# A change to a kernel

A Trainium2 kernel in raw Bass. Each change is traced through the code before it is run; then its result is given, and at the end why.

## The inputs

From the reference program:

~~~python
kernel_name = 'mk_cond_resid_d2_seqx_r8_168db9'
~~~

The reference program's inputs, by name, type and shape:

~~~text
x: float32 [16, 128, 128]
fside_Bx8_0: float32 [16, 8]
condB_sharedgateprob: float32 [16]
itok_B_0_8: int32 [16]
L0_cond_Wg: float32 [8, 128, 512]
L0_cond_Wu: float32 [8, 128, 512]
L0_cond_Wd: float32 [8, 512, 128]
L0_cond_Sg: float32 [128, 512]
L0_cond_Su: float32 [128, 512]
L0_cond_Sd: float32 [512, 128]
L1_cond_W1: float32 [10, 128, 32]
L1_cond_b1: float32 [10, 32]
L1_cond_W2: float32 [10, 32, 128]
L1_cond_b2: float32 [10, 128]
L1_cond_gamma: float32 [10, 128]
L1_cond_beta: float32 [10, 128]
~~~

## The kernel

This version passes the check below.

~~~python
from contextlib import ExitStack
import concourse.bass as bass
from concourse import mybir
P = 128
B, S, D = 16, 128, 128
NE, F = 9, 512
CHUNKS = F // P
TILES = 4
BATCHES = B // TILES
N = BATCHES * S
A = 32
LANGS = 10
LAG = 3
LN_EPS = 1e-5
WARM_UP = 9
W_COLS = 3 * F
GX_SLOTS = 3
W_SCALE = 64.0
X_SCALE = 8.0
H_SCALE = 32.0
HIDDEN_RESCALE = H_SCALE / (W_SCALE * X_SCALE)
OUT_RESCALE = 1.0 / (W_SCALE * H_SCALE)
F32 = mybir.dt.float32
F16 = mybir.dt.float16
I32 = mybir.dt.int32
ALU = mybir.AluOpType
ACT = mybir.ActivationFunctionType
GROUPS = [(t, e) for e in range(NE) for t in (0, 1)] + [(2, e) for e in range(NE)] + [(3, e) for e in range(NE)]
STEPS = [(t, e, f) for t, e in GROUPS for f in range(CHUNKS)]
LAST = len(STEPS) - 1
DOWN_STEP = {t: max(n for n, (u, _, _) in enumerate(STEPS) if u == t) + LAG for t in range(TILES)}
JOB_AT = [DOWN_STEP[0] + 1, DOWN_STEP[0] + 21, DOWN_STEP[2] + 1]
GX_AT = {}
for g in range(2, len(GROUPS)):
    for q in range(BATCHES):
        GX_AT.setdefault(max(CHUNKS * (g - 1) - 1 + q, 0), []).append((g, q))
GX_AT[1] = [(1, 0), (1, 1)]
GX_AT[2] = [(1, 2), (1, 3)]
W_AT = {2 * CHUNKS * e + s: (e + 1, third) for e in range(NE - 1) for third, s in enumerate((2, 4, 6))}
def build(nc, xT, weights, gates, language, w1, w2b2, b1, affine, out):
    with ExitStack() as ctx:
        def sb(name, shape, dt):
            return ctx.enter_context(nc.sbuf_tensor(name, shape, dt))
        def bank(name):
            return ctx.enter_context(nc.psum_tensor(name, [P, N], F32))
        def sem(name):
            return ctx.enter_context(nc.semaphore(name))
        x_full = sb("x_full", [P, TILES * N], F32)
        x_hi = sb("x_hi", [P, TILES * N], F16)
        x_lo = sb("x_lo", [P, TILES * N], F16)
        gx_hi = sb("gx_hi", [P, GX_SLOTS * N], F16)
        gx_lo = sb("gx_lo", [P, GX_SLOTS * N], F16)
        w_full = sb("w_full", [P, NE * W_COLS], F32)
        w_hi = sb("w_hi", [P, NE * W_COLS], F16)
        w_lo = sb("w_lo", [P, NE * W_COLS], F16)
        warm = sb("warm", [P, F], F16)
        gates_in = sb("gates_in", [P, B * NE], F32)
        rest = sb("rest", [P, B], F32)
        coef = sb("coef", [P, NE * B], F32)
        silu = sb("silu", [P, 2 * N], F32)
        hidden = sb("hidden", [P, 2 * N], F32)
        h_hi = sb("h_hi", [P, CHUNKS * N], F16)
        h_lo = sb("h_lo", [P, CHUNKS * N], F16)
        ident = sb("ident", [P, P], F32)
        ids = sb("ids", [1, B], I32)
        w1_sb = sb("w1_sb", [P, BATCHES * A], F32)
        w2b2_sb = sb("w2b2_sb", [A + 1, BATCHES * D], F32)
        b1_sb = sb("b1_sb", [A, BATCHES], F32)
        affine_sb = sb("affine_sb", [P, B * 2 * D], F32)
        x2T = sb("x2T", [P, N], F32)
        adapt_h = sb("adapt_h", [A + 1, N], F32)
        x2 = sb("x2", [P, N], F32)
        x2_beta = sb("x2_beta", [P, N], F32)
        y = sb("y", [P, N], F32)
        scaled = sb("scaled", [P, N], F32)
        result = sb("result", [P, TILES * N], F32)
        stats = sb("stats", [P, BATCHES * 6], F32)
        mean_sum = sb("mean_sum", [P, BATCHES], F32)
        mean_diff = sb("mean_diff", [P, BATCHES], F32)
        dev_sum = sb("dev_sum", [P, BATCHES], F32)
        between = sb("between", [P, BATCHES], F32)
        mean = sb("mean", [P, BATCHES], F32)
        var_eps = sb("var_eps", [P, BATCHES], F32)
        rstd = sb("rstd", [P, BATCHES], F32)
        minus_half = sb("minus_half", [P, BATCHES], F32)
        gate_ps = [bank("gate_ps0"), bank("gate_ps1")]
        up_ps = [bank("up_ps0"), bank("up_ps1")]
        moe_ps = [bank("moe_ps0"), bank("moe_ps1")]
        adapt_ps = bank("adapt_ps")
        x2_ps = bank("x2_ps")
        back_ps = adapt_ps
        last_tile = TILES - 1
        last_moe_ps = moe_ps[last_tile % 2]
        tail_in_ps = [adapt_ps, moe_ps[0], x2_ps, last_moe_ps]
        tail_y_ps = gate_ps + up_ps
        gates_loaded = sem("gates_loaded")
        ids_loaded = sem("ids_loaded")
        x_loaded = [sem(f"x_loaded{t}") for t in range(TILES)]
        w0_loaded = [sem(f"w0_loaded{i}") for i in range(3)]
        w_loaded = [sem(f"w_loaded{e}") for e in range(1, NE)]
        adapter_loaded = sem("adapter_loaded")
        affine_loaded = sem("affine_loaded")
        stored = sem("stored")
        warm_ready = sem("warm_ready")
        coef_ready = sem("coef_ready")
        rest_ready = sem("rest_ready")
        x_hi_ready = sem("x_hi_ready")
        x_lo_ready = sem("x_lo_ready")
        x_rest_hi_ready = sem("x_rest_hi_ready")
        x_rest_ready = sem("x_rest_ready")
        w_hi_ready = sem("w_hi_ready")
        w_lo_ready = sem("w_lo_ready")
        gx_hi_ready = sem("gx_hi_ready")
        gx_lo_ready = sem("gx_lo_ready")
        gate_done = sem("gate_done")
        up_done = sem("up_done")
        down_done = sem("down_done")
        silu_ready = sem("silu_ready")
        hidden_ready = sem("hidden_ready")
        h_hi_ready = sem("h_hi_ready")
        h_lo_ready = sem("h_lo_ready")
        ident_zeroed = sem("ident_zeroed")
        consts_ready = sem("consts_ready")
        ones_ready = sem("ones_ready")
        x2T_ready = sem("x2T_ready")
        adapt_done = sem("adapt_done")
        x2_transposed = sem("x2_transposed")
        adapt_h_ready = sem("adapt_h_ready")
        x2_ready = sem("x2_ready")
        back_done = sem("back_done")
        y_ready = sem("y_ready")
        stats_ready = sem("stats_ready")
        halves_ready = sem("halves_ready")
        between_ready = sem("between_ready")
        mean_ready = sem("mean_ready")
        var_eps_ready = sem("var_eps_ready")
        rstd_ready = sem("rstd_ready")
        x2_beta_ready = sem("x2_beta_ready")
        scaled_ready = sem("scaled_ready")
        result_ready = sem("result_ready")
        def cols(tensor, index, width, rows=P):
            return tensor[0:rows, index * width:(index + 1) * width]
        def expert_w(tensor, e, third, f):
            return cols(tensor, (e * 3 + third) * CHUNKS + f, P)
        def gx_part(tensor, g, q):
            return cols(tensor, (g % GX_SLOTS) * BATCHES + q, S)
        gx_order = [(0, q) for q in range(BATCHES)] + [gq for n in sorted(GX_AT) for gq in GX_AT[n]]
        gx_count = {gq: i + 1 for i, gq in enumerate(gx_order)}
        block = ctx.enter_context(nc.Block())
        @block.sync
        def _(sp):
            sp.dma_start(cols(x_full, 0, N), xT[0]).then_inc(x_loaded[0], 16)
            for third in range(2):
                sp.dma_start(cols(w_full, third, F), weights[0, :, third * F:(third + 1) * F]).then_inc(w0_loaded[third], 16)
            sp.dma_start(cols(x_full, 1, N), xT[1]).then_inc(x_loaded[1], 16)
            sp.dma_start(cols(w_full, 2, F), weights[0, :, 2 * F:]).then_inc(w0_loaded[2], 16)
            for e in range(1, NE):
                sp.dma_start(cols(w_full, e, W_COLS), weights[e]).then_inc(w_loaded[e - 1], 16)
                if e in (2, 3):
                    sp.dma_start(cols(x_full, e, N), xT[e]).then_inc(x_loaded[e], 16)
            sp.wait_ge(ids_loaded, 16)
            def load_adapter(t):
                for q in range(BATCHES):
                    lang = sp.value_load(ids[0:1, t * BATCHES + q:t * BATCHES + q + 1], min_val=0, max_val=LANGS - 1)
                    one = bass.ds(lang, 1)
                    sp.dma_start(cols(w1_sb, q, A), w1[one].rearrange("l h a -> (l h) a")).then_inc(adapter_loaded, 16)
                    sp.dma_start(cols(w2b2_sb, q, D, A + 1),
                                 w2b2[one].rearrange("l a h -> (l a) h")).then_inc(adapter_loaded, 16)
                    sp.dma_start(b1_sb[:, q:q + 1], b1[one].rearrange("l a o -> (l a) o")).then_inc(adapter_loaded, 16)
            load_adapter(0)
            for b in range(B):
                lang = sp.value_load(ids[0:1, b:b + 1], min_val=0, max_val=LANGS - 1)
                sp.dma_start(cols(affine_sb, b, 2 * D),
                             affine[bass.ds(lang, 1)].to_broadcast([P, 2 * D])).then_inc(affine_loaded, 16)
            for t in range(TILES - 1):
                sp.wait_ge(back_done, t + 1)
                load_adapter(t + 1)
                sp.wait_ge(result_ready, BATCHES * (t + 1))
                sp.dma_start(out[t].rearrange("s b h -> s (b h)"), cols(result, t, N)).then_inc(stored, 16)
            sp.wait_ge(result_ready, BATCHES * last_tile + BATCHES // 2)
            sp.dma_start(out[last_tile, :, 0:BATCHES // 2].rearrange("s b h -> s (b h)"),
                         cols(result, 2 * last_tile, N // 2)).then_inc(stored, 16)
            sp.wait_ge(stored, 16 * (TILES - 1 + 2))
        @block.tensor
        def _(pe):
            def gate(n):
                t, e, f = STEPS[n]
                hi, lo, psum = expert_w(w_hi, e, 0, f), expert_w(w_lo, e, 0, f), gate_ps[n % 2][:, :]
                if f == 0 and t == 0:
                    pe.wait_ge(w_hi_ready, 3 * e + 1)
                if n > 1:
                    pe.wait_ge(silu_ready, n - 1)
                if n == 0:
                    pe.wait_ge(x_hi_ready, 1)
                nc.tensor.matmul(psum, hi, cols(x_hi, t, N), start=True, stop=False)
                if n == 0:
                    pe.wait_ge(x_lo_ready, 1)
                nc.tensor.matmul(psum, hi, cols(x_lo, t, N), start=False, stop=False)
                if f == 0 and t == 0:
                    pe.wait_ge(w_lo_ready, 3 * e + 1)
                nc.tensor.matmul(psum, lo, cols(x_hi, t, N), start=False, stop=True).then_inc(gate_done, 1)
            def up(n):
                t, e, f = STEPS[n]
                g = n // CHUNKS
                hi, lo, psum = expert_w(w_hi, e, 1, f), expert_w(w_lo, e, 1, f), up_ps[n % 2][:, :]
                if f == 0 and t == 0:
                    pe.wait_ge(w_hi_ready, 3 * e + 2)
                if f == 0:
                    pe.wait_ge(gx_hi_ready, gx_count[g, BATCHES - 1])
                if n > 1:
                    pe.wait_ge(hidden_ready, n - 1)
                nc.tensor.matmul(psum, hi, cols(gx_hi, g % GX_SLOTS, N), start=True, stop=False)
                if f == 0:
                    pe.wait_ge(gx_lo_ready, gx_count[g, BATCHES - 1])
                nc.tensor.matmul(psum, hi, cols(gx_lo, g % GX_SLOTS, N), start=False, stop=False)
                if f == 0 and t == 0:
                    pe.wait_ge(w_lo_ready, 3 * e + 2)
                nc.tensor.matmul(psum, lo, cols(gx_hi, g % GX_SLOTS, N), start=False, stop=True).then_inc(up_done, 1)
            def down(n):
                t, e, f = STEPS[n]
                hi, lo, psum = expert_w(w_hi, e, 2, f), expert_w(w_lo, e, 2, f), moe_ps[t % 2][:, :]
                if f == 0 and t == 0:
                    pe.wait_ge(w_lo_ready, 3 * e + 3)
                if f == 0 and e == 0 and t > 1:
                    pe.wait_ge(x2T_ready, t - 1)
                start, stop = e == 0 and f == 0, e == NE - 1 and f == CHUNKS - 1
                pe.wait_ge(h_hi_ready, n + 1)
                nc.tensor.matmul(psum, hi, cols(h_hi, f, N), start=start, stop=False)
                nc.tensor.matmul(psum, lo, cols(h_hi, f, N), start=False, stop=False)
                pe.wait_ge(h_lo_ready, n + 1)
                nc.tensor.matmul(psum, hi, cols(h_lo, f, N), start=False, stop=stop).then_inc(down_done, 1)
            def adapter_in(t):
                pe.wait_ge(x2T_ready, t + 1)
                pe.wait_ge(adapter_loaded, 16 * 3 * BATCHES * (t + 1))
                if t > 0:
                    pe.wait_ge(y_ready, BATCHES * t)
                    pe.wait_ge(x2_ready, t)
                for q in range(BATCHES):
                    last = nc.tensor.matmul(cols(adapt_ps, q, S, A), cols(w1_sb, q, A), cols(x2T, q, S),
                                            start=True, stop=True)
                last.then_inc(adapt_done, 1)
                pe.wait_ge(consts_ready, 1)
                for q in range(BATCHES):
                    last = nc.tensor.transpose(cols(x2_ps, q, S), cols(x2T, q, S), ident[:, :])
                last.then_inc(x2_transposed, 1)
            def adapter_back(t):
                pe.wait_ge(adapt_h_ready, BATCHES * (t + 1))
                for q in range(BATCHES):
                    last = nc.tensor.matmul(cols(back_ps, q, S), cols(adapt_h, q, S, A + 1),
                                            cols(w2b2_sb, q, D, A + 1), start=True, stop=True)
                last.then_inc(back_done, 1)
            pe.wait_ge(warm_ready, 1)
            for _ in range(WARM_UP):
                nc.tensor.matmul(moe_ps[0][:, :], warm[:, 0:P], warm[:, :], start=True, stop=True)
            gate(0)
            gate(1)
            for n in range(LAST + 1):
                t, e, f = STEPS[n]
                if f == 0 and n < 2 * CHUNKS * NE and t == 1 and e == 0 or f == 0 and n >= 2 * CHUNKS * NE and e == 0:
                    pe.wait_ge(x_rest_ready, t)
                if n > 1:
                    gate(n)
                up(n)
                if n >= LAG:
                    down(n - LAG)
                for job, at in enumerate(JOB_AT):
                    if n == at + 1:
                        adapter_in(job)
                    if n == at + 4:
                        adapter_back(job)
            for n in range(LAST + 1 - LAG, LAST + 1):
                down(n)
            pe.wait_ge(adapter_loaded, 16 * 3 * BATCHES * TILES)
            for q in range(BATCHES):
                pe.wait_ge(x2T_ready, last_tile + q + 1)
                nc.tensor.matmul(tail_in_ps[q][0:A, 0:S], cols(w1_sb, q, A), cols(x2T, q, S),
                                 start=True, stop=True).then_inc(adapt_done, 1)
            for q in range(BATCHES):
                nc.tensor.matmul(tail_y_ps[q][:, 0:D], cols(x2T, q, S), ident[:, :], start=True, stop=False,
                                 is_transpose=True)
                pe.wait_ge(adapt_h_ready, BATCHES * last_tile + q + 1)
                nc.tensor.matmul(tail_y_ps[q][:, 0:D], cols(adapt_h, q, S, A + 1), cols(w2b2_sb, q, D, A + 1),
                                 start=False, stop=True).then_inc(back_done, 1)
            pe.wait_ge(affine_loaded, 16 * B)
            for q in range(BATCHES):
                beta = slice((last_tile * BATCHES + q) * 2 * D + D, (last_tile * BATCHES + q + 1) * 2 * D)
                nc.tensor.matmul(cols(x2_ps, q, S), cols(x2T, q, S), ident[:, :], start=True, stop=False,
                                 is_transpose=True)
                last = nc.tensor.matmul(cols(x2_ps, q, S), adapt_h[A:A + 1, q * S:(q + 1) * S],
                                        affine_sb[A:A + 1, beta], start=False, stop=True)
            last.then_inc(x2_transposed, 1)
        @block.scalar
        def _(act):
            nc.scalar.preload_act_table(ACT.Silu)
            act.dma_start(gates_in[:, :], gates.to_broadcast([P, B * NE])).then_inc(gates_loaded, 16)
            act.dma_start(ids[:, :], language).then_inc(ids_loaded, 16)
            def gated_x_hi(g, q):
                t, e = GROUPS[g]
                batch = t * BATCHES + q
                if t > 0 and e == 0 and q == 0:
                    act.wait_ge(x_loaded[t], 16)
                nc.scalar.activation(gx_part(gx_hi, g, q), cols(x_full, batch, S), ACT.Copy,
                                     scale=coef[:, e * B + batch:e * B + batch + 1]).then_inc(gx_hi_ready, 1)
            def weight_hi(e, third):
                if e == 0:
                    act.wait_ge(w0_loaded[third], 16)
                elif third == 0:
                    act.wait_ge(w_loaded[e - 1], 16)
                nc.scalar.activation(cols(w_hi, 3 * e + third, F), cols(w_full, 3 * e + third, F), ACT.Copy,
                                     scale=W_SCALE).then_inc(w_hi_ready, 1)
            def silu_of(n):
                act.wait_ge(gate_done, n + 1)
                if n > 1:
                    act.wait_ge(hidden_ready, n - 1)
                nc.scalar.activation(cols(silu, n % 2, N), gate_ps[n % 2][:, :], ACT.Silu,
                                     scale=1.0 / W_SCALE).then_inc(silu_ready, 1)
            def hidden_hi(n):
                act.wait_ge(hidden_ready, n + 1)
                nc.scalar.activation(cols(h_hi, n % CHUNKS, N), cols(hidden, n % 2, N), ACT.Copy).then_inc(h_hi_ready, 1)
            def adapter_relu(t):
                act.wait_ge(adapt_done, t + 1)
                act.wait_ge(adapter_loaded, 16 * 3 * BATCHES * (t + 1))
                for q in range(BATCHES):
                    nc.scalar.activation(cols(adapt_h, q, S, A), cols(adapt_ps, q, S, A), ACT.Relu,
                                         bias=b1_sb[:, q:q + 1]).then_inc(adapt_h_ready, 1)
                act.wait_ge(x2_transposed, t + 1)
                if t > 0:
                    act.wait_ge(x2_beta_ready, t)
                    act.wait_ge(y_ready, BATCHES * t)
                nc.scalar.activation(x2[:, :], x2_ps[:, :], ACT.Copy).then_inc(x2_ready, 1)
            act.wait_ge(x_loaded[0], 16)
            nc.scalar.activation(cols(x_hi, 0, N), cols(x_full, 0, N), ACT.Copy).then_inc(x_hi_ready, 1)
            weight_hi(0, 0)
            act.wait_ge(coef_ready, 1)
            for q in range(BATCHES):
                gated_x_hi(0, q)
            weight_hi(0, 1)
            for n in range(LAST + 1):
                silu_of(n)
                if n == 0:
                    weight_hi(0, 2)
                if n > 0:
                    hidden_hi(n - 1)
                if n in W_AT:
                    weight_hi(*W_AT[n])
                for g, q in GX_AT.get(n, ()):
                    gated_x_hi(g, q)
                for job, at in enumerate(JOB_AT):
                    if n == at + 2:
                        adapter_relu(job)
            hidden_hi(LAST)
            for q in range(BATCHES):
                act.wait_ge(adapt_done, last_tile + q + 1)
                nc.scalar.activation(cols(adapt_h, q, S, A), tail_in_ps[q][0:A, 0:S], ACT.Relu,
                                     bias=b1_sb[:, q:q + 1]).then_inc(adapt_h_ready, 1)
            act.wait_ge(result_ready, BATCHES * TILES)
            act.dma_start(out[last_tile, :, BATCHES // 2:].rearrange("s b h -> s (b h)"),
                          cols(result, 2 * TILES - 1, N // 2)).then_inc(stored, 16)
        @block.vector
        def _(dve):
            def gated_x_lo(g, q):
                t, e = GROUPS[g]
                batch = t * BATCHES + q
                dve.wait_ge(gx_hi_ready, gx_count[g, q])
                nc.vector.scalar_tensor_tensor(out=gx_part(gx_lo, g, q), in0=cols(x_full, batch, S),
                                               scalar=coef[:, e * B + batch:e * B + batch + 1],
                                               in1=gx_part(gx_hi, g, q), op0=ALU.mult,
                                               op1=ALU.subtract).then_inc(gx_lo_ready, 1)
            def weight_lo(e, third):
                dve.wait_ge(w_hi_ready, 3 * e + third + 1)
                nc.vector.scalar_tensor_tensor(out=cols(w_lo, 3 * e + third, F), in0=cols(w_full, 3 * e + third, F),
                                               scalar=W_SCALE, in1=cols(w_hi, 3 * e + third, F), op0=ALU.mult,
                                               op1=ALU.subtract).then_inc(w_lo_ready, 1)
            def hidden_of(n):
                dve.wait_ge(silu_ready, n + 1)
                if n > 1:
                    dve.wait_ge(h_lo_ready, n - 1)
                dve.wait_ge(up_done, n + 1)
                nc.vector.scalar_tensor_tensor(out=cols(hidden, n % 2, N), in0=cols(silu, n % 2, N),
                                               scalar=HIDDEN_RESCALE, in1=up_ps[n % 2][:, :], op0=ALU.mult,
                                               op1=ALU.mult).then_inc(hidden_ready, 1)
            def hidden_lo(n):
                dve.wait_ge(h_hi_ready, n + 1)
                nc.vector.tensor_tensor(cols(h_lo, n % CHUNKS, N), cols(hidden, n % 2, N), cols(h_hi, n % CHUNKS, N),
                                        ALU.subtract).then_inc(h_lo_ready, 1)
            def moe_out(t):
                dve.wait_ge(down_done, DOWN_STEP[t] - LAG + 1)
                if t > 0:
                    dve.wait_ge(x2_transposed, t)
                nc.vector.scalar_tensor_tensor(out=x2T[:, :], in0=moe_ps[t % 2][:, :], scalar=OUT_RESCALE,
                                               in1=cols(x_full, t, N), op0=ALU.mult,
                                               op1=ALU.add).then_inc(x2T_ready, 1)
            def norm_stats(t, q):
                done = t * BATCHES + q + 1
                if q == 0:
                    dve.wait_ge(back_done, t + 1)
                    dve.wait_ge(x2_ready, t + 1)
                nc.vector.tensor_tensor(cols(y, q, D), cols(back_ps, q, D), cols(x2, q, D),
                                        ALU.add).then_inc(y_ready, 1)
                dve.wait_ge(y_ready, done)
                nc.vector.bn_stats(cols(stats, q, 6), cols(y, q, D)).then_inc(stats_ready, 1)
            def norm_moments(t):
                half = stats[:, :].rearrange("p (q s) -> p q s", s=6)
                mean_even, dev_even, mean_odd, dev_odd = half[:, :, 1], half[:, :, 2], half[:, :, 4], half[:, :, 5]
                dve.wait_ge(stats_ready, BATCHES * (t + 1))
                nc.vector.tensor_tensor(mean_sum[:, :], mean_even, mean_odd, ALU.add).then_inc(halves_ready, 1)
                nc.vector.tensor_tensor(mean_diff[:, :], mean_even, mean_odd, ALU.subtract).then_inc(halves_ready, 1)
                nc.vector.scalar_tensor_tensor(out=dev_sum[:, :], in0=dev_even, scalar=D * LN_EPS, in1=dev_odd,
                                               op0=ALU.add, op1=ALU.add).then_inc(halves_ready, 1)
                dve.wait_ge(halves_ready, 3 * (t + 1))
                nc.vector.tensor_scalar(mean[:, :], mean_sum[:, :], 0.5, None, ALU.mult).then_inc(mean_ready, 1)
                nc.vector.scalar_tensor_tensor(out=between[:, :], in0=mean_diff[:, :], scalar=0.25,
                                               in1=mean_diff[:, :], op0=ALU.mult,
                                               op1=ALU.mult).then_inc(between_ready, 1)
                dve.wait_ge(between_ready, t + 1)
                nc.vector.scalar_tensor_tensor(out=var_eps[:, :], in0=dev_sum[:, :], scalar=1.0 / D,
                                               in1=between[:, :], op0=ALU.mult,
                                               op1=ALU.add).then_inc(var_eps_ready, 1)
            def norm_scaled(t, q, y_q):
                gamma = cols(affine_sb, 2 * (t * BATCHES + q), D)
                nc.vector.scalar_tensor_tensor(out=cols(scaled, q, D), in0=y_q, scalar=mean[:, q:q + 1], in1=gamma,
                                               op0=ALU.subtract, op1=ALU.mult).then_inc(scaled_ready, 1)
            def norm_result(t, q, x2_beta_q):
                dve.wait_ge(rstd_ready, t + 1)
                dve.wait_ge(scaled_ready, t * BATCHES + q + 1)
                nc.vector.scalar_tensor_tensor(out=cols(result, t * BATCHES + q, D), in0=cols(scaled, q, D),
                                               scalar=rstd[:, q:q + 1], in1=x2_beta_q,
                                               op0=ALU.mult, op1=ALU.add).then_inc(result_ready, 1)
            def norm_out(t, q):
                dve.wait_ge(affine_loaded, 16 * B)
                dve.wait_ge(mean_ready, t + 1)
                norm_scaled(t, q, cols(y, q, D))
                dve.wait_ge(x2_beta_ready, t + 1)
                norm_result(t, q, cols(x2_beta, q, D))
            def job_part(t, at):
                if 5 <= at < 9:
                    norm_stats(t, at - 5)
                if at == 9:
                    norm_moments(t)
                if 11 <= at < 15:
                    norm_out(t, at - 11)
            nc.vector.memset(warm[:, :], 0.0).then_inc(warm_ready, 1)
            nc.vector.memset(adapt_h[A:A + 1, :], 1.0).then_inc(ones_ready, 1)
            dve.wait_ge(x_hi_ready, 1)
            nc.vector.tensor_tensor(cols(x_lo, 0, N), cols(x_full, 0, N), cols(x_hi, 0, N),
                                    ALU.subtract).then_inc(x_lo_ready, 1)
            weight_lo(0, 0)
            dve.wait_ge(coef_ready, 1)
            for q in range(BATCHES):
                gated_x_lo(0, q)
            weight_lo(0, 1)
            for n in range(LAST + 1):
                hidden_of(n)
                for job, at in enumerate(JOB_AT):
                    if n == at:
                        moe_out(job)
                if n == 0:
                    weight_lo(0, 2)
                if n > 0:
                    hidden_lo(n - 1)
                if n in W_AT:
                    weight_lo(*W_AT[n])
                for g, q in GX_AT.get(n, ()):
                    gated_x_lo(g, q)
                for job, at in enumerate(JOB_AT):
                    job_part(job, n - at)
            hidden_lo(LAST)
            dve.wait_ge(down_done, LAST + 1)
            for q in range(BATCHES):
                nc.vector.scalar_tensor_tensor(out=cols(x2T, q, S), in0=cols(last_moe_ps, q, S), scalar=OUT_RESCALE,
                                               in1=cols(x_full, last_tile * BATCHES + q, S), op0=ALU.mult,
                                               op1=ALU.add).then_inc(x2T_ready, 1)
            for q in range(BATCHES):
                dve.wait_ge(back_done, last_tile + q + 1)
                nc.vector.bn_stats(cols(stats, q, 6), tail_y_ps[q][:, 0:D]).then_inc(stats_ready, 1)
            norm_moments(last_tile)
            dve.wait_ge(mean_ready, TILES)
            for q in range(BATCHES):
                norm_scaled(last_tile, q, tail_y_ps[q][:, 0:D])
            dve.wait_ge(x2_transposed, TILES)
            for q in range(BATCHES):
                norm_result(last_tile, q, cols(x2_ps, q, D))
        @block.gpsimd
        def _(pool):
            pool.wait_ge(gates_loaded, 16)
            shared_in = gates_in[:, B * (NE - 1):]
            nc.gpsimd.tensor_scalar(rest[:, :], shared_in, -X_SCALE, X_SCALE, ALU.mult,
                                    ALU.add).then_inc(rest_ready, 1)
            nc.gpsimd.tensor_scalar(coef[:, (NE - 1) * B:], shared_in, X_SCALE, None, ALU.mult)
            pool.wait_ge(rest_ready, 1)
            per_expert = coef[:, 0:(NE - 1) * B].rearrange("p (e b) -> p e b", b=B)
            nc.gpsimd.tensor_tensor(per_expert, gates_in[:, 0:B * (NE - 1)].rearrange("p (b e) -> p e b", b=B),
                                    rest[:, :].rearrange("p (o b) -> p o b", o=1).to_broadcast([P, NE - 1, B]),
                                    ALU.mult).then_inc(coef_ready, 1)
            for t in range(1, TILES):
                pool.wait_ge(x_loaded[t], 16)
                nc.gpsimd.tensor_copy(cols(x_hi, t, N), cols(x_full, t, N)).then_inc(x_rest_hi_ready, 1)
                pool.wait_ge(x_rest_hi_ready, t)
                nc.gpsimd.tensor_tensor(cols(x_lo, t, N), cols(x_full, t, N), cols(x_hi, t, N),
                                        ALU.subtract).then_inc(x_rest_ready, 1)
            nc.gpsimd.memset(ident[:, :], 0.0).then_inc(ident_zeroed, 1)
            nc.gpsimd.memset(minus_half[:, :], -0.5).then_inc(ident_zeroed, 1)
            pool.wait_ge(ident_zeroed, 2)
            nc.gpsimd.affine_select(out=ident[:, :], in_=ident[:, :], compare_op=ALU.not_equal, fill=1.0, base=0,
                                    pattern=[[-1, P]], channel_multiplier=1).then_inc(consts_ready, 1)
            affine_v = affine_sb[:, :].rearrange("p (q two h) -> p q two h", two=2, h=D)
            x2_v = x2[:, :].rearrange("p (q h) -> p q h", h=D)
            x2_beta_v = x2_beta[:, :].rearrange("p (q h) -> p q h", h=D)
            pool.wait_ge(affine_loaded, 16 * B)
            for t in range(TILES):
                if t < last_tile:
                    pool.wait_ge(x2_ready, t + 1)
                    if t > 0:
                        pool.wait_ge(result_ready, BATCHES * t)
                    beta = affine_v[:, t * BATCHES:(t + 1) * BATCHES, 1]
                    nc.gpsimd.tensor_tensor(x2_beta_v, x2_v, beta, ALU.add).then_inc(x2_beta_ready, 1)
                pool.wait_ge(var_eps_ready, t + 1)
                nc.gpsimd.tensor_tensor(rstd[:, :], var_eps[:, :], minus_half[:, :], ALU.pow).then_inc(rstd_ready, 1)
_OUT = "out_dram"
def kernel(**inputs):
    import numpy as np
    import concourse.bacc as bacc
    from concourse.bass_utils import run_bass_kernel_spmd
    a = {name: np.asarray(value) for name, value in inputs.items()}
    wg = np.concatenate([a["L0_cond_Wg"], a["L0_cond_Sg"][None]])
    wu = np.concatenate([a["L0_cond_Wu"], a["L0_cond_Su"][None]])
    wd = np.concatenate([a["L0_cond_Wd"], a["L0_cond_Sd"][None]])
    wd = wd.reshape(NE, CHUNKS, P, D).transpose(0, 2, 1, 3).reshape(NE, P, F)
    arrays = {
        "xT": a["x"].reshape(TILES, N, D).transpose(0, 2, 1),
        "weights": np.concatenate([wg, wu, wd], axis=2),
        "gates": np.concatenate([a["fside_Bx8_0"].reshape(1, -1), a["condB_sharedgateprob"].reshape(1, B)], axis=1),
        "language": a["itok_B_0_8"].reshape(1, B),
        "w1": a["L1_cond_W1"],
        "w2b2": np.concatenate([a["L1_cond_W2"], a["L1_cond_b2"][:, None]], axis=1),
        "b1": a["L1_cond_b1"][:, :, None],
        "affine": np.concatenate([a["L1_cond_gamma"], a["L1_cond_beta"]], axis=1),
    }
    nc = bacc.Bacc("TRN2", target_bir_lowering=False, num_devices=1)
    args = []
    for name in list(arrays):
        arrays[name] = np.ascontiguousarray(arrays[name])
        args.append(nc.dram_tensor(name, arrays[name].shape, mybir.dt.from_np(arrays[name].dtype),
                                   kind="ExternalInput").ap())
    out = nc.dram_tensor(_OUT, (TILES, S, BATCHES, D), F32, kind="ExternalOutput").ap()
    build(nc, *args, out)
    done = run_bass_kernel_spmd(nc, [arrays], core_ids=[0])
    return done.results[0][_OUT].transpose(0, 2, 1, 3).reshape(B, S, D)
~~~

## The check

Each version is built for the chip and then run in the instruction-level simulator with its race detector on. The run must end, and the outputs must be finite and agree with the reference within bounds. A version can fail by a data race, a semaphore race, a deadlock, NaN or inf, wrong values, a read of memory that it has not written, or a refusal by the build. The simulator fills memory that was never written with NaN and refuses most reads of bytes that still belong to an earlier tile. The race detector takes semaphore waits and drains, with what follows from them, as order. Queue order serves between TensorE's matmuls and transposes, except in the row-tile case below; on another engine it does not order a compute instruction's write after an earlier compute instruction's read, whatever the distance. It also counts as data races, when nothing orders them, two engines on one PSUM bank and 32-partition quadrant, reads included; two matmuls from different row tiles of one tiling mode into one bank and quadrant; and two Pool instructions in which different Q7 cores both read or both write the same 16 partitions, the cores being counted from each operand's start partition. A wait on an engine's compute instruction covers its earlier compute instructions. Most reads of SBUF or PSUM bytes last written under another tensor's name are refused, padding included.

## Change 1, to the kernel above

~~~diff
--- before.py
+++ after.py
@@ -9,6 +9,8 @@
 BATCHES = B // TILES
 N = BATCHES * S
 A = 32
+TALL = 64
+PAIRS = BATCHES // 2
 LANGS = 10
 LAG = 3
 LN_EPS = 1e-5
@@ -63,12 +65,12 @@
         h_lo = sb("h_lo", [P, CHUNKS * N], F16)
         ident = sb("ident", [P, P], F32)
         ids = sb("ids", [1, B], I32)
-        w1_sb = sb("w1_sb", [P, BATCHES * A], F32)
-        w2b2_sb = sb("w2b2_sb", [A + 1, BATCHES * D], F32)
-        b1_sb = sb("b1_sb", [A, BATCHES], F32)
+        w1_sb = sb("w1_sb", [P, BATCHES * TALL], F32)
+        w2b2_sb = sb("w2b2_sb", [P, PAIRS * D], F32)
+        b1_sb = sb("b1_sb", [P, PAIRS], F32)
         affine_sb = sb("affine_sb", [P, B * 2 * D], F32)
         x2T = sb("x2T", [P, N], F32)
-        adapt_h = sb("adapt_h", [A + 1, N], F32)
+        adapt_h = sb("adapt_h", [P, PAIRS * S], F32)
         x2 = sb("x2", [P, N], F32)
         x2_beta = sb("x2_beta", [P, N], F32)
         y = sb("y", [P, N], F32)
@@ -88,7 +90,7 @@
         moe_ps = [bank("moe_ps0"), bank("moe_ps1")]
         adapt_ps = bank("adapt_ps")
         x2_ps = bank("x2_ps")
-        back_ps = adapt_ps
+        back_ps = [adapt_ps, x2_ps]
         last_tile = TILES - 1
         last_moe_ps = moe_ps[last_tile % 2]
         tail_in_ps = [adapt_ps, moe_ps[0], x2_ps, last_moe_ps]
@@ -121,7 +123,7 @@
         h_lo_ready = sem("h_lo_ready")
         ident_zeroed = sem("ident_zeroed")
         consts_ready = sem("consts_ready")
-        ones_ready = sem("ones_ready")
+        adapter_preset = sem("adapter_preset")
         x2T_ready = sem("x2T_ready")
         adapt_done = sem("adapt_done")
         x2_transposed = sem("x2_transposed")
@@ -142,6 +144,9 @@
             return tensor[0:rows, index * width:(index + 1) * width]
         def expert_w(tensor, e, third, f):
             return cols(tensor, (e * 3 + third) * CHUNKS + f, P)
+        def stacked(tensor, q, width, rows=TALL):
+            low = q % 2 * TALL
+            return tensor[low:low + rows, q // 2 * width:(q // 2 + 1) * width]
         def gx_part(tensor, g, q):
             return cols(tensor, (g % GX_SLOTS) * BATCHES + q, S)
         gx_order = [(0, q) for q in range(BATCHES)] + [gq for n in sorted(GX_AT) for gq in GX_AT[n]]
@@ -159,14 +164,15 @@
                 if e in (2, 3):
                     sp.dma_start(cols(x_full, e, N), xT[e]).then_inc(x_loaded[e], 16)
             sp.wait_ge(ids_loaded, 16)
+            sp.wait_ge(adapter_preset, 2)
             def load_adapter(t):
                 for q in range(BATCHES):
                     lang = sp.value_load(ids[0:1, t * BATCHES + q:t * BATCHES + q + 1], min_val=0, max_val=LANGS - 1)
                     one = bass.ds(lang, 1)
-                    sp.dma_start(cols(w1_sb, q, A), w1[one].rearrange("l h a -> (l h) a")).then_inc(adapter_loaded, 16)
-                    sp.dma_start(cols(w2b2_sb, q, D, A + 1),
+                    sp.dma_start(w1_sb[:, q * TALL:q * TALL + A], w1[one].rearrange("l h a -> (l h) a")).then_inc(adapter_loaded, 16)
+                    sp.dma_start(stacked(w2b2_sb, q, D, A + 1),
                                  w2b2[one].rearrange("l a h -> (l a) h")).then_inc(adapter_loaded, 16)
-                    sp.dma_start(b1_sb[:, q:q + 1], b1[one].rearrange("l a o -> (l a) o")).then_inc(adapter_loaded, 16)
+                    sp.dma_start(stacked(b1_sb, q, 1, A), b1[one].rearrange("l a o -> (l a) o")).then_inc(adapter_loaded, 16)
             load_adapter(0)
             for b in range(B):
                 lang = sp.value_load(ids[0:1, b:b + 1], min_val=0, max_val=LANGS - 1)
@@ -236,7 +242,7 @@
                     pe.wait_ge(y_ready, BATCHES * t)
                     pe.wait_ge(x2_ready, t)
                 for q in range(BATCHES):
-                    last = nc.tensor.matmul(cols(adapt_ps, q, S, A), cols(w1_sb, q, A), cols(x2T, q, S),
+                    last = nc.tensor.matmul(stacked(adapt_ps, q, S), cols(w1_sb, q, TALL), cols(x2T, q, S),
                                             start=True, stop=True)
                 last.then_inc(adapt_done, 1)
                 pe.wait_ge(consts_ready, 1)
@@ -244,10 +250,11 @@
                     last = nc.tensor.transpose(cols(x2_ps, q, S), cols(x2T, q, S), ident[:, :])
                 last.then_inc(x2_transposed, 1)
             def adapter_back(t):
-                pe.wait_ge(adapt_h_ready, BATCHES * (t + 1))
+                pe.wait_ge(adapt_h_ready, PAIRS * (t + 1))
+                pe.wait_ge(x2_ready, t + 1)
                 for q in range(BATCHES):
-                    last = nc.tensor.matmul(cols(back_ps, q, S), cols(adapt_h, q, S, A + 1),
-                                            cols(w2b2_sb, q, D, A + 1), start=True, stop=True)
+                    last = nc.tensor.matmul(cols(back_ps[q % 2], q // 2, D), stacked(adapt_h, q, S, A + 1),
+                                            stacked(w2b2_sb, q, D, A + 1), start=True, stop=True)
                 last.then_inc(back_done, 1)
             pe.wait_ge(warm_ready, 1)
             for _ in range(WARM_UP):
@@ -273,20 +280,20 @@
             pe.wait_ge(adapter_loaded, 16 * 3 * BATCHES * TILES)
             for q in range(BATCHES):
                 pe.wait_ge(x2T_ready, last_tile + q + 1)
-                nc.tensor.matmul(tail_in_ps[q][0:A, 0:S], cols(w1_sb, q, A), cols(x2T, q, S),
+                nc.tensor.matmul(stacked(tail_in_ps[q][:, 0:S], q % 2, S), cols(w1_sb, q, TALL), cols(x2T, q, S),
                                  start=True, stop=True).then_inc(adapt_done, 1)
             for q in range(BATCHES):
                 nc.tensor.matmul(tail_y_ps[q][:, 0:D], cols(x2T, q, S), ident[:, :], start=True, stop=False,
                                  is_transpose=True)
-                pe.wait_ge(adapt_h_ready, BATCHES * last_tile + q + 1)
-                nc.tensor.matmul(tail_y_ps[q][:, 0:D], cols(adapt_h, q, S, A + 1), cols(w2b2_sb, q, D, A + 1),
+                pe.wait_ge(adapt_h_ready, PAIRS * last_tile + q + 1)
+                nc.tensor.matmul(tail_y_ps[q][:, 0:D], stacked(adapt_h, q, S, A + 1), stacked(w2b2_sb, q, D, A + 1),
                                  start=False, stop=True).then_inc(back_done, 1)
             pe.wait_ge(affine_loaded, 16 * B)
             for q in range(BATCHES):
                 beta = slice((last_tile * BATCHES + q) * 2 * D + D, (last_tile * BATCHES + q + 1) * 2 * D)
                 nc.tensor.matmul(cols(x2_ps, q, S), cols(x2T, q, S), ident[:, :], start=True, stop=False,
                                  is_transpose=True)
-                last = nc.tensor.matmul(cols(x2_ps, q, S), adapt_h[A:A + 1, q * S:(q + 1) * S],
+                last = nc.tensor.matmul(cols(x2_ps, q, S), adapt_h[A:A + 1, q // 2 * S:(q // 2 + 1) * S],
                                         affine_sb[A:A + 1, beta], start=False, stop=True)
             last.then_inc(x2_transposed, 1)
         @block.scalar
@@ -320,9 +327,9 @@
             def adapter_relu(t):
                 act.wait_ge(adapt_done, t + 1)
                 act.wait_ge(adapter_loaded, 16 * 3 * BATCHES * (t + 1))
-                for q in range(BATCHES):
-                    nc.scalar.activation(cols(adapt_h, q, S, A), cols(adapt_ps, q, S, A), ACT.Relu,
-                                         bias=b1_sb[:, q:q + 1]).then_inc(adapt_h_ready, 1)
+                for pair in range(PAIRS):
+                    nc.scalar.activation(cols(adapt_h, pair, S), cols(adapt_ps, pair, S), ACT.Relu,
+                                         bias=b1_sb[:, pair:pair + 1]).then_inc(adapt_h_ready, 1)
                 act.wait_ge(x2_transposed, t + 1)
                 if t > 0:
                     act.wait_ge(x2_beta_ready, t)
@@ -351,8 +358,8 @@
             hidden_hi(LAST)
             for q in range(BATCHES):
                 act.wait_ge(adapt_done, last_tile + q + 1)
-                nc.scalar.activation(cols(adapt_h, q, S, A), tail_in_ps[q][0:A, 0:S], ACT.Relu,
-                                     bias=b1_sb[:, q:q + 1]).then_inc(adapt_h_ready, 1)
+                nc.scalar.activation(stacked(adapt_h, q, S), stacked(tail_in_ps[q][:, 0:S], q % 2, S), ACT.Relu,
+                                     bias=stacked(b1_sb, q, 1)).then_inc(adapt_h_ready, 1)
             act.wait_ge(result_ready, BATCHES * TILES)
             act.dma_start(out[last_tile, :, BATCHES // 2:].rearrange("s b h -> s (b h)"),
                           cols(result, 2 * TILES - 1, N // 2)).then_inc(stored, 16)
@@ -395,7 +402,7 @@
                 if q == 0:
                     dve.wait_ge(back_done, t + 1)
                     dve.wait_ge(x2_ready, t + 1)
-                nc.vector.tensor_tensor(cols(y, q, D), cols(back_ps, q, D), cols(x2, q, D),
+                nc.vector.tensor_tensor(cols(y, q, D), cols(back_ps[q % 2], q // 2, D), cols(x2, q, D),
                                         ALU.add).then_inc(y_ready, 1)
                 dve.wait_ge(y_ready, done)
                 nc.vector.bn_stats(cols(stats, q, 6), cols(y, q, D)).then_inc(stats_ready, 1)
@@ -440,7 +447,6 @@
                 if 11 <= at < 15:
                     norm_out(t, at - 11)
             nc.vector.memset(warm[:, :], 0.0).then_inc(warm_ready, 1)
-            nc.vector.memset(adapt_h[A:A + 1, :], 1.0).then_inc(ones_ready, 1)
             dve.wait_ge(x_hi_ready, 1)
             nc.vector.tensor_tensor(cols(x_lo, 0, N), cols(x_full, 0, N), cols(x_hi, 0, N),
                                     ALU.subtract).then_inc(x_lo_ready, 1)
@@ -498,6 +504,8 @@
                 pool.wait_ge(x_rest_hi_ready, t)
                 nc.gpsimd.tensor_tensor(cols(x_lo, t, N), cols(x_full, t, N), cols(x_hi, t, N),
                                         ALU.subtract).then_inc(x_rest_ready, 1)
+            nc.gpsimd.memset(w1_sb[:, :], 0.0).then_inc(adapter_preset, 1)
+            nc.gpsimd.memset(b1_sb[:, :], 1.0).then_inc(adapter_preset, 1)
             nc.gpsimd.memset(ident[:, :], 0.0).then_inc(ident_zeroed, 1)
             nc.gpsimd.memset(minus_half[:, :], -0.5).then_inc(ident_zeroed, 1)
             pool.wait_ge(ident_zeroed, 2)
~~~

### Trace

**1. Hunks in order.**
- Constants: `TALL = 64`, `PAIRS = 2`.
- Buffers: `w1_sb` [128, 256], `w2b2_sb` [128, 256], `b1_sb` [128, 2], `adapt_h` [128, 256].
- `back_ps` becomes two banks, `adapt_ps` and `x2_ps`.
- Semaphore `ones_ready` goes and `adapter_preset` comes. Helper `stacked` puts odd q at partition 64.
- SP: wait on `adapter_preset` 2, new DMA targets.
- PE: `adapter_in` writes 64-row halves of `adapt_ps`. `adapter_back` waits on pair counts and on `x2_ready`, then writes two banks. The tail matmuls and the beta row are re-addressed.
- ACT: two Relus per job instead of four; the tail Relus cover 64 rows.
- DVE: the y operand is re-addressed and the ones memset is removed.
- Pool: memsets of `w1_sb` to 0.0 and `b1_sb` to 1.0.

**2. Space and addresses.** Per partition `w1_sb` grows by 512 bytes, while `w2b2_sb` and `adapt_h` each shrink by 1024, so the total falls. `stacked(adapt_h, q, S)` gives q=0 rows 0:64 cols 0:128; q=1 rows 64:128 cols 0:128; q=2 rows 0:64 cols 128:256; q=3 rows 64:128 cols 128:256. No overlap, nothing out of range.

**3. Who writes the ones row now?** The DVE memset of row 32 is gone. Pool zeroes all of `w1_sb`, and the DMA fills only `w1_sb[:, q * TALL:q * TALL + A]`, so stationary columns 32..63 of each q stay zero. PSUM rows 32..63 and 96..127 become 0. `b1_sb` is 1.0 there, because the DMAs cover only rows 0:32 and 64:96. Relu(0 + 1) = 1, so `adapt_h` rows 32 and 96 hold 1.0. Every byte the Relu reads is written: `adapt_ps` on 128 partitions by q and q+1, `b1_sb` by the full memset.

**4. Are the presets ordered before the DMAs and the readers?** Both memsets increment `adapter_preset`; SP waits for 2, the full total, before `load_adapter(0)`. PE and ACT wait on `adapter_loaded` at 192(t+1), which covers all DMAs issued so far, and those follow the presets. The two memsets touch different tensors from partition 0, so each Q7 core keeps its own partitions.

Can SP's new wait stall for ever? Pool first needs `gates_loaded` and `x_loaded[1..3]`. ACT issues the gates DMA at its start, and SP has already issued tiles 1, 2 and 3 before the wait. Pool's later `affine_loaded` wait comes after the memsets. No cycle forms.

**5. Reloading adapters.** For t=0, `load_adapter(1)` waits `back_done` 1. That PE instruction follows the `w1_sb` reads and the `w2b2_sb` reads. ACT's `b1_sb` reads precede it through `adapt_h_ready` 2. The same chain holds for t=2, with `back_done` 3 and `adapt_h_ready` 6. The odd-half DMAs write 64:97 and 64:96, disjoint from the even half.

**6. `adapter_in` outputs.** M=64, K=128, output at partition 0 or 64: column tiles in one bank on separate quadrants, with the full row span. The Trainium skill's PSUM page says different column tiles may access one bank on disjoint partitions. Each matmul has `start=True`; q=2 clears the bits for quadrants 0 and 1 but not q=0's data, and nothing accumulates there.

**7. `adapter_back` and row tiles.** K=33 at partition 0 (even q) and 64 (odd q) gives two row tiles. Could they meet in one bank? q=0 and q=2 go to `adapt_ps` columns 0 and 128; q=1 and q=3 go to `x2_ps` columns 0 and 128. Each bank receives one row tile only. Start 64 with 33 rows stays inside the lower half, and lhsT and rhs start together at 64:97.

Earlier contents: `adapt_ps` is read by ACT before `adapt_h_ready` 2(t+1). `x2_ps` is read by the x2 copy before `x2_ready` t+1, the added wait. Both orders are closed by semaphores, and the ACT reads themselves wait for the full-array writes.

**8. Does the new `x2_ready` wait deadlock?** PE at n=at+4 waits for ACT's `adapter_relu` at n=at+2. That needs `adapt_done` and `x2_transposed` from PE at n=at+1, gate through at+2 and up through at+1, all already issued. For t=1 it also needs `x2_beta_ready` 1 and `y_ready` 4, from job 0, which finishes by about at+14, while job 1 starts at +20. Nothing depends on the waiting `adapter_back`.

**9. DVE reads.** y reads `back_ps[q % 2]` at column q // 2, matching the writes. It waits `back_done` t+1; a wait on q=3 covers earlier matmuls. ACT has finished with `x2_ps` by `x2_ready`. The next `adapter_in` waits `y_ready` 4t, so all four reads of both banks precede the new writes.

**10. Counts into the tail.** Three jobs leave `adapt_h_ready` at 6. PE waits `PAIRS * 3 + q + 1` = 7, 8, 9, 10; the tail Relus increment four times. These match.

**11. Tail banks.** `stacked(tail_in_ps[q][:, 0:S], q % 2, S)` puts odd q at rows 64:128, columns 0:128. `x2_ps` at q=2 was last read by job 2's y on DVE, before the `x2T_ready` increments that PE awaits. `moe_ps[1]` at q=3 waits `x2T_ready` 7, after the last x2T read of that bank. ACT reads `stacked(b1_sb, q, 1)` on the same partitions as its input and output. Its write to `adapt_h` follows `adapt_done` 4+q, later than `adapter_back(2)`.

**12. Tail accumulation across row tiles.** For q=1, the full-array transpose into `gate_ps1` precedes a K=33 matmul at row 64 in the same bank. Is that a row-tile clash? The transpose spans all 128 rows, so the two are not row tiles of one tiling mode. The unchanged beta matmul at row 32 after a transpose into `x2_ps` has this same form in a version that passes. Odd-q and even-q matmuls go to separate `tail_y_ps` banks.

**13. Beta row.** `adapt_h[A:A + 1, q // 2 * S:...]` reads row 32 of the pair's columns, holding 1.0 from the even q's tail Relu, awaited through `adapt_h_ready` 10. That wait also covers ACT's read of `x2_ps` at q=2 before it is rewritten. `affine_sb` also starts at row 32.

**14. Weighing.** No fault was found. The riskiest new access is the odd-q `adapter_back` write into `x2_ps`, closed by `pe.wait_ge(x2_ready, t + 1)` on one side and `pe.wait_ge(y_ready, BATCHES * t)` on the other. The remaining doubt is how row tile 64 is treated after a full-array transpose. The forecast is a pass.

Verdict before the run: it passes the check (chance of passing: 86 in 100).

### Result

The version passed the check. It also gave the right result on a Trainium2 chip.

## Why change 1 passed

A near version failed with a data race:

~~~text
PsumBankConflict: PSUM bank conflict (core 0): PE WRITE(x2_ps) and the earlier PE WRITE(x2_ps) both use PSUM bank 7, partitions 0-31, and nothing orders them: the earlier instruction is PE instruction #1355 and engine PE is only synchronized with PE instructions through #1345. PSUM collision: two Tensor Engine matmuls from different row tiles (stationary operands at SBUF partitions 32 and 96, tiling mode 32x128) write the same PSUM bank quadrant (partitions 0-127 and 0-127) without ordering. The PE array runs different row tiles of one tiling mode concurrently; on trn2 this is NRT error 1004 (PSUM_COLLISION) at 4 or more fp32 columns per matmul and silently wrong sums at 1-2 columns.
[cut]
~~~

From that version to this one:

~~~diff
--- before.py
+++ after.py
@@ -294,7 +294,6 @@
                 nc.tensor.matmul(cols(x2_ps, q, S), cols(x2T, q, S), ident[:, :], start=True, stop=False,
                                  is_transpose=True)
-                ones = q % 2 * TALL + A
-                last = nc.tensor.matmul(cols(x2_ps, q, S), adapt_h[ones:ones + 1, q // 2 * S:(q // 2 + 1) * S],
-                                        affine_sb[ones:ones + 1, beta], start=False, stop=True)
+                last = nc.tensor.matmul(cols(x2_ps, q, S), adapt_h[A:A + 1, q // 2 * S:(q // 2 + 1) * S],
+                                        affine_sb[A:A + 1, beta], start=False, stop=True)
             last.then_inc(x2_transposed, 1)
         @block.scalar
~~~

The easiest place to break was the tail's beta loop. All four iterations write `x2_ps`, and no wait stands inside the loop. After the stacking, `adapt_h` holds ones at partition 32 and at partition 96, and either gives the same value. The choice therefore only fixes which row tile the matmul runs in.

This version reads `adapt_h[A:A + 1, ...]` and `affine_sb[A:A + 1, beta]` for every q. All four K=1 matmuls start at partition 32, in one row tile, and queue order is enough between them.

The near version used `ones = q % 2 * TALL + A`, that is 32, 96, 32, 96. Its message names exactly that: stationary operands at partitions 32 and 96, tiling mode 32x128, both writing `x2_ps`, bank 7, with nothing ordering them. It does not say which two q met; likely neighbouring ones. The transposes between them did not order them.

The deciding rule is stated by the check and the message: different row tiles of one tiling mode may not write one bank and quadrant unordered. The Trainium skill's PSUM page agrees, giving error 1004 at four or more fp32 columns; these writes have 128.

The same rule is met in `adapter_back` by `back_ps[q % 2]`: start 0 goes only to `adapt_ps`, start 64 only to `x2_ps`.

The trace in hindsight. The forecast was right. Step 7 applied the deciding rule to `adapter_back`. Step 13 had the decisive line, "reads row 32 of the pair's columns", but drew no row-tile conclusion from it, and step 14 ranked `adapter_back` riskiest.

Step 8, "Nothing depends on the waiting `adapter_back`", is false: `norm_stats` and SP both wait on `back_done`. The order still holds, because what `adapter_back(t)` awaits comes from earlier work.

Step 12, "The unchanged beta matmul", is false: the columns of its `adapt_h` operand changed from `q * S:(q + 1) * S` to `q // 2 * S:(q // 2 + 1) * S`; that operand's row 32 stayed.

The doubt about row tile 64 after a full-array transpose is settled for the check, and the chip run gave the right result.

To carry over. When a change stacks operands at different start partitions, list for every small-K matmul its start partition and its PSUM bank, including one-row matmuls where either copy of a constant would do. Different row tiles of one tiling mode need separate banks or quadrants, or a wait or an explicit drain between them.
